# A change to a kernel

A Trainium2 kernel in raw Bass. Each change is traced through the code before it is run; then its result is given, and at the end why.

## The inputs

From the reference program:

~~~python
kernel_name = 'mk_metaformer_d2_conv_nchw256_r4_7bec02'
~~~

The reference program's inputs, by name, type and shape:

~~~text
x: float32 [16, 64, 16, 16]
L0_conv_w_qkv: float32 [768, 64]
L0_conv_w_out: float32 [64, 256]
L0_conv_b_out: float32 [64]
L0_ffn_W_gat: float32 [64, 16]
L0_ffn_att_src: float32 [4, 4]
L0_ffn_att_dst: float32 [4, 4]
L0_ffn_b_gat: float32 [16]
L0_ffn_ln_gamma: float32 [16]
L0_ffn_ln_beta: float32 [16]
L0_ffn_W1: float32 [4, 64, 128]
L0_ffn_b1: float32 [4, 128]
L0_ffn_W2: float32 [4, 128, 64]
L0_ffn_b2: float32 [4, 64]
L0_ffn_edge_index: int32 [2, 262144]
L1_conv_W_qkv: float32 [384, 64]
L1_conv_W_out: float32 [64, 128]
L1_conv_b_out: float32 [64]
L1_conv_g_norm: float32 [64]
L1_conv_g_out: float32 [64]
L1_ffn_Wg: float32 [64, 8]
L1_ffn_bg: float32 [8]
L1_ffn_W1: float32 [8, 64, 256]
L1_ffn_b1: float32 [8, 256]
L1_ffn_W2: float32 [8, 256, 64]
L1_ffn_b2: float32 [8, 64]
~~~

## The kernel

This version passes the check below. Parts that the changes do not touch are left out, as marked.

~~~python
import math
from contextlib import ExitStack
import concourse.bass as bass
from concourse import mybir
F32 = mybir.dt.float32
BF16 = mybir.dt.bfloat16
F16 = mybir.dt.float16
FP8 = mybir.dt.float8e4
I32 = mybir.dt.int32
ALU = mybir.AluOpType
ACT = mybir.ActivationFunctionType
X = mybir.AxisListType.X
RMAX = bass.bass_isa.ReduceOp.max
P = 128
B, C, HW = 16, 64, 256
NODES = B * HW
NT = NODES // P
QT = 8
NQ = NT // QT
# ... lines 20 to 23 left out
NE1, HID1 = 8, 256
NH1 = HID1 // P
RING = 12
# ... lines 27 to 41 left out
NPART = 3
# ... lines 43 to 46 left out
FV = F0 + HEADS
# ... lines 48 to 83 left out
def metaformer(nc, ins, table_s, table_d, out):
    (x, w_qkv0, w_out0, b_out0, W_gat, att_src, att_dst, b_gat, ln_gamma, ln_beta, W1_0, b1_0, W2_0, b2_0,
     edges, w_qkv1, w_out1, b_out1, g_norm, g_out, Wg, bg, W1_1, b1_1, W2_1, b2_1) = ins
    with ExitStack() as ctx:
# ... lines 88 to 90 left out
        def sem(name):
            if name not in sems:
                sems[name] = ctx.enter_context(nc.semaphore(name))
            return sems[name]
        PS = ctx.enter_context(nc.psum_tensor("PS", [P, 8, 512], F32))
# ... lines 96 to 111 left out
        mhalf = sb("mhalf", [P, QT])
        bst = sb("bst", [P, NT, 6])
# ... lines 114 to 119 left out
        b1r1 = sb("b1r1", [NE1 * NH1, P])
        wkvT0 = sb("wkvT0", [P, 512])
        wqkvT1 = sb("wqkvT1", [P, 384])
        cols = sb("cols", [P, 3 * C + NE0 + NE1 * NH1])
# ... lines 124 to 132 left out
        b2x3 = sb("b2x3", [3 * NE1, C])
        b2s = sb("b2s", [C + 3 * NE1, 3, C], BF16)
# ... lines 135 to 137 left out
        wg = sb("wg", [P, NE1])
        bgb = sb("bgb", [P, NE1])
# ... lines 140 to 143 left out
        xt = sb("xt", [P, NT, C])
        xn = sb("xn", [P, NT, C])
        sq = sb("sq", [P, NT, C])
        num = sb("num", [P, 2, NT, FV])
        red = sb("red", [P, 8, NT])
        xq = sb("xq", [P, NODES // 2])
# ... lines 150 to 153 left out
        oute = sb("oute", [P, NT, NE0, C])
# ... lines 155 to 157 left out
        ekt = big[:, 2048:4096].rearrange("p (a t n) -> p a t n", a=2, t=QT)
# ... lines 159 to 169 left out
        pairs = sq[:, :, :].rearrange("p t c -> p (t c)")[:, 0:2 * P].rearrange("p (k n) -> p k n", k=2)
        acc_s = big[0:FM, 0:NV]
        rings = [big[:, 512 * k:512 * (k + 1)] for k in range(8)] + [wide[:, 4096 + 512 * k:4096 + 512 * (k + 1)]
                                                                     for k in range(RING - 8)]
        words = wide[:, NT * NE0 * C - 4 * HC:].bitcast(I32).rearrange("p (k n) -> p k n", k=4)
        ob = big[:, 4096:6144]
        gT = wide[0:C + 3 * NE1, 6144:7168].bitcast(BF16)
# ... lines 177 to 182 left out
        w1_1 = keys[:, 0:NE1 * HID1]
        w2_1 = big2[:, :].rearrange("p (e k n) -> p e k n", e=NE1, k=NH1)
# ... lines 185 to 200 left out
        tab_s = sb("tab_s", [P, NT, FS])
        tab_d = sb("tab_d", [P, NT, FD])
# ... lines 203 to 222 left out
        parts = msg[:, :].rearrange("p (a j k f) -> p a j k f", a=2, k=NPART, f=FV)
        bounds = msg[:, 0:4 * GC].bitcast(I32).rearrange("p (a c) -> p a c", a=2)
        pick = msg[0:C + 3 * NE1, 0:NE1 * P].rearrange("p (e n) -> p e n", e=NE1)
        gparts = msg[:, NE1 * P:NE1 * P + NT * 3 * NE1].rearrange("p (t a e) -> p t a e", t=NT, a=3)
        nod = sb("nod", [P, 6, NT, HEADS])
        dres = nod[:, 5, :, :].rearrange("p (t u) h -> p t u h", u=2)
        sc = iota_v[:, :].bitcast(F32).rearrange("p (k t e) -> p k t e", k=4, t=NT)
        rows_d = nc.dram_tensor("rows_dram", (GC, P), BF16, kind="Internal").ap()
        deal_d = nc.dram_tensor("deal_dram", ((CC + 1) * 2 * P,), F32, kind="Internal").ap()
        hid0 = xn[:, 0:XT0 * NE0 // C, :].rearrange("p t c -> p (t c)").rearrange("p (e n) -> p e n", e=NE0)
        block = ctx.enter_context(nc.Block())
        def hidden_bank(m):
# ... lines 235 to 242 stand in the diff
            return PS[:, (0, 1, 4, 5)[u % 4], :]
        def qe(u):
            return big[:, 4096 + 512 * (u % 4):4096 + 512 * (u % 4 + 1)].rearrange("p (k d) -> p k d", d=HEAD_DIM)
        def half_rows(h):
            return slice(C * h, C * (h + 1))
        def rounds_before(stage):
            return NQ * ("ln3r", "ln4").index(stage)
        def chunks_before(stage):
            return NQ * ("ln0", "ln1", "ln2").index(stage)
        def units_before(L):
            return 2 * NQ if L == "c1" else 0
# ... lines 254 to 259 stand in the diff
        def bc(ap, axis, n):
            a = ap.unsqueeze(axis)
            shape = list(a.shape)
            shape[axis] = n
            return a.broadcast_to(shape)
        def one_hot_of(n, j):
            a, b = SPANS[EB * n + j]
            at = (n % 2) * half + j * SPAN_MAX
            return one_v[:, at:at + b - a]
        def row_turned(k):
# ... lines 270 to 275 left out
        def row(v, n=P):
            return v.unsqueeze(0).broadcast_to([n, v.shape[0]])
        @block.sync
        def _(sp):
            ei = edges.rearrange("a (p n) -> p a n", p=P)
            for h in range(2):
                sp.dma_start(xq[half_rows(h), :].rearrange("c (b n) -> c b n", b=B),
# ... lines 283 to 311 left out
            for dst, src in (
                (b2x3[0:NE1, :], b2_1), (b2x3[NE1:2 * NE1, :], b2_1), (b2x3[2 * NE1:, :], b2_1),
                (wg[0:C, :], Wg), (wg[C:P, :], Wg), (bgb[:, :], row(bg)),
# ... lines 315 to 345 left out
            sp.dma_start(last[:, :], table_s[NODES - 1:NODES, :].broadcast_to([P, FS])).then_inc(sem("last_in"), 16)
# ... lines 347 to 356 left out
            for tile in (pick, b2s):
                sp.dma_start(tile[gate_rows(1), :, :], tile[gate_rows(0), :, :]).then_inc(sem("spread_rows_in"), 16)
            sp.wait_ge(sem("sums_read"), 1)
            for h in range(2):
                sp.dma_start(w1_1[C * h:C * (h + 1), :].rearrange("p (e n) -> p e n", e=NE1),
# ... lines 362 to 364 left out
            for p in range(4):
                sp.wait_ge(sem("y_made"), p + 1)
# ... lines 367 to 372 left out
        def _(pool):
# ... lines 374 to 401 left out
            def split_weights():
# ... lines 403 to 407 left out
                def split(src, n, parts, r0, r1):
                    split_step(nc.gpsimd.tensor_copy(parts[0], src))
                    split_step(nc.gpsimd.tensor_tensor(r0, src, parts[0], ALU.subtract))
                    split_step(nc.gpsimd.tensor_copy(parts[1], r0))
# ... lines 412 to 422 left out
            def inverse_roots(stage, scale, eps):
                for q in range(NQ):
# ... lines 425 to 427 left out
                    nc.gpsimd.tensor_tensor(r, var, mhalf[:, 0:QT], ALU.pow).then_inc(sem("ln_rstd"), 1)
# ... lines 429 to 469 left out
            nc.gpsimd.memset(pick[gate_rows(0), :, :], 0.0).then_inc(sem("pick_steps"), 1)
# ... lines 471 to 480 left out
        def _(act):
# ... lines 482 to 491 left out
            def last_quarter(stage):
                act.wait_ge(sem(f"{stage}_root"), 1)
                for t in range(QT * (NQ - 1), NT):
                    ins = nc.scalar.activation(xn[:, t, :], xt[:, t, :], ACT.Identity, scale=red[:, 3, t:t + 1],
                                               bias=red[:, 6, t:t + 1])
# ... lines 497 to 499 left out
            nc.scalar.copy(wkvT0[:, :], PS[:, 4, :]).then_inc(sem("weights_made"), 1)
            nc.scalar.copy(wqkvT1[:, :], PS[:, 5, 0:384]).then_inc(sem("weights_made"), 1)
            nc.scalar.copy(cols[:, 0:3 * C], PS[:, 6, 0:3 * C]).then_inc(sem("weights_made"), 1)
            nc.scalar.copy(cols[:, 3 * C:], PS[:, 6, 3 * C:3 * C + NE0 + NE1 * NH1]).then_inc(sem("weights_made"), 1)
            def channel_major(stage, scale=None):
                for k in range(NQ):
                    act.wait_ge(sem("cm_turned"), chunks_before(stage) + k + 1)
                    src = PS[:, 6 + k % 2, :]
                    dst = xq[:, 512 * k:512 * (k + 1)]
                    if scale is None:
                        ins = nc.scalar.copy(dst, src)
# ... lines 511 to 513 left out
            def pixel_softmax(L, G, yscale=1.0):
                N = NQ * G
                for u in range(N + 1):
                    v = u - 1
                    if u >= 1:
# ... lines 519 to 521 left out
                        nc.scalar.copy(ekt[:, v % 2, 4:8, :], PS[:, 5, :].rearrange("p (t n) -> p t n", n=P))\
                            .then_inc(sem("att_ekt_a"), 1)
                    if u < N:
                        q, g = u // G, u % G
# ... lines 526 to 528 left out
                        for b in range(QB):
                            nc.scalar.activation(ek[:, u % 2, HW * b:HW * (b + 1)].rearrange("p (a n) -> p a n", a=2),
                                                 PS[:, 2 * (u % 2):2 * (u % 2) + 2, P * b:P * (b + 1)],
                                                 ACT.Exp, bias=nmx[:, u, b:b + 1],
                                                 accum_out=ksum[:, g, QB * q + b:QB * q + b + 1])\
                                .then_inc(sem("att_kexp"), 1)
                    if u >= 1:
                        q, g = v // G, v % G
# ... lines 537 to 546 left out
            for k, (a, b) in enumerate(KT):
                nc.scalar.copy(dealt[0:b - a, k, :].rearrange("p (a n) -> p a n", a=2),
                               bc(PS[0:b - a, 5, P * k:P * (k + 1)], 1, 2)).then_inc(sem("keys_copied"), 1)
            for h in range(2):
                act.wait_ge(sem("c0_mmade"), h + 1)
                nc.scalar.copy(MT[:, 8 * h:8 * (h + 1), :], PS[:, 6 + h, :].rearrange("p (b n) -> p b n", n=C))\
                    .then_inc(sem("c0_mt"), 1)
            act.wait_ge(sem("keys_turned"), 2)
            nc.scalar.copy(mixed, PS[:, 5, 0:CC]).then_inc(sem("keys_copied"), 1)
            def row_copy(k):
                a, b = SLABS[k]
                act.wait_ge(sem("row_turned"), k + 1)
                nc.scalar.copy(rowT[0:b - a, k, :], row_turned(k)).then_inc(sem("row_copied"), 1)
# ... lines 560 to 564 left out
            for k in range(2):
                nc.scalar.copy(tab_s.rearrange("p (i h) f -> p h i f", h=2)[:, k, :, :], scores[k][:, :, 0:FS]).then_inc(sem("tab_s_made"), 1)
            for k in range(2):
                nc.scalar.copy(tab_d.rearrange("p (i h) f -> p h i f", h=2)[:, k, :, 0:HEADS], scores[k][:, :, FS:W24])\
                    .then_inc(sem("tab_d_made"), 1)
            row_copy(0)
            def edge_exps(i, b):
                act.wait_ge(sem("edge_scores"), i + 1)
                act.wait_ge(sem("const0"), 4)
                nc.scalar.activation(exps[:, b, :, :], es[:, 2, :, :], ACT.Exp).then_inc(sem("edge_exps"), 1)
            def message_part(i, b, k):
                act.wait_ge(sem("values_made" if k == 0 else "first_rests"), i + 1)
                nc.scalar.copy(parts[:, b, :, k, :], vrest[:, :, :] if k else val[:, b, :, :]).then_inc(sem(f"part{k}"), 1)
# ... lines 578 to 581 left out
            def expert_out(m):
                act.wait_ge(sem("o0_made"), m + 1)
                nc.scalar.copy(wide[:, NE0 * C * m:NE0 * C * (m + 1)],
                               PS[:, 6 + m % 2, 0:NE0 * C]).then_inc(sem("oute_made"), 1)
            def count_copy(k, dst, src):
                act.wait_ge(sem("counts"), k + 1)
                nc.scalar.copy(dst, src).then_inc(sem("counts_copied"), 1)
# ... lines 589 to 600 left out
            for n in range(NBLK):
# ... lines 602 to 612 left out
                if n in (3, 5):
                    k = (n - 3) // 2
                    act.wait_ge(sem("node_scores"), k + 1)
                    nc.scalar.activation(nod[:, 2 + k, :, :], nod[:, k, :, :], ACT.Exp).then_inc(sem("node_exps"), 1)
# ... lines 617 to 629 left out
            nc.scalar.copy(acc_s[:, 0:NV // 2], PS[0:FM, 0:2, :].rearrange("p a n -> p (a n)")).then_inc(sem("acc_a"), 1)
            act.wait_ge(sem("gate_in0"), 1)
            nc.scalar.activation(sc[:, 2, :, 0:NE0], sc[:, 1, :, 0:NE0], ACT.Exp).then_inc(sem("gate_exp0"), 1)
            last_quarter("ln2")
            channel_major("ln2", gn1[:, 0:1])
            for u in range(8 + 1):
                if u < 8:
                    act.wait_ge(sem("q_shifted"), u + 1)
                    nc.scalar.activation(qe(u), qe(u), ACT.Exp).then_inc(sem("q_exp"), 1)
                if u >= 1:
                    act.wait_ge(sem("q_turned"), u)
                    nc.scalar.copy(qc[:, 512 * (u - 1):512 * u], PS[:, 2 + (u - 1) % 2, :]).then_inc(sem("qc_made"), 1)
            pixel_softmax("c1", 1, gn1[:, 0:1])
            squares("ln3r")
# ... lines 644 to 650 stand in the diff
                    act.wait_ge(sem("h1_used"), (m - RING) // 4 * 4 + 4)
# ... lines 652 to 672 stand in the diff
            pe.wait_ge(sem("ident_made"), 1)
            pe.wait_ge(sem("x_in"), 32)
            for q in range(NQ):
                if q >= 2:
                    pe.wait_ge(sem("xt_made"), q - 1)
                for i in range(QT // 2):
                    ins = tr(PS[:, q % 2, P * i:P * (i + 1)], xq[:, 512 * q + P * i:512 * q + P * (i + 1)], ident[:, :])
                ins.then_inc(sem("xt_turned"), 1)
            pe.wait_ge(sem("conv_weights_in"), 160)
            for g in range(4):
                ins = tr(PS[:, 4, P * g:P * (g + 1)], wkv0[:, g, :, :].rearrange("p k c -> p (k c)"), ident[:, :])
            ins.then_inc(sem("weights_turned"), 1)
            for g in range(3):
                ins = tr(PS[:, 5, P * g:P * (g + 1)], wqkv1[:, g, :, :].rearrange("p k c -> p (k c)"), ident[:, :])
            ins.then_inc(sem("weights_turned"), 1)
            for g in range(2):
                tr(PS[:, 6, C * g:C * (g + 1)], wo0[:, P * g:P * (g + 1)], ident[0:C, 0:C])
            tr(PS[:, 6, 2 * C:3 * C], wo1[:, :], ident[0:C, 0:C])
            tr(PS[:, 6, 3 * C:3 * C + NE0], b1r0[:, :], ident[0:NE0, 0:NE0])
            n1 = NE1 * NH1
            tr(PS[:, 6, 3 * C + NE0:3 * C + NE0 + n1], b1r1[:, :], ident[0:n1, 0:n1]).then_inc(sem("weights_turned"), 1)
            def channel_major(stage, first):
                for k in range(NQ):
                    if k < NQ - 1:
# ... lines 697 to 701 left out
                    elif k == 0:
                        first()
                    for i in range(4):
                        t = QT * k + 2 * i
                        ins = tr(PS[:, 6 + k % 2, P * i:P * (i + 1)], xn[:, t:t + 2, :].rearrange("p a c -> p (a c)"),
                                 ident[:, :])
                    ins.then_inc(sem("cm_turned"), 1)
            def keys_of(L, G, wk, stage, u):
                q, g = u // G, u % G
# ... lines 711 to 713 left out
                for h in range(2):
                    r = half_rows(h)
                    ins = mm(PS[:, 2 * (u % 2) + h, :], wk(g)[r, :], xq[r, 512 * q:512 * (q + 1)],
                             start=True, stop=True)
                ins.then_inc(sem("att_kmade"), 1)
            def context_of(L, G, u):
                q, g = u // G, u % G
# ... lines 721 to 723 left out
                for i in range(QT):
                    ins = tr(PS[:, 4 + i // 4, P * (i % 4):P * (i % 4 + 1)], ek[:, u % 2, P * i:P * (i + 1)], ident[:, :])
# ... lines 726 to 730 left out
                for j in range(QB // 2):
                    for s in range(2):
                        for h in range(2):
                            i = 2 * (2 * j + h) + s
                            ins = mm(PS[half_rows(h), 6, P * j:P * (j + 1)], xn[:, QT * q + i, :], ekt[:, u % 2, i, :],
                                     start=(s == 0), stop=(s == 1), skip_group_check=True)
                ins.then_inc(sem("att_ymade"), 1)
            def attention(L, G, wk, wv, wo, stage, after=lambda u: None):
                N = NQ * G
                for u in range(N + 3):
                    if u < N:
                        keys_of(L, G, wk, stage, u)
                    if 1 <= u <= N:
                        context_of(L, G, u - 1)
                    if 2 <= u <= N + 1:
                        q, g = (u - 2) // G, (u - 2) % G
# ... lines 747 to 749 left out
                        mm(PS[:, 7, :], wv(g), Ys[L == "c1"][:, g, QB * q:QB * (q + 1), :].rearrange("c b n -> c (b n)"),
                           start=True, stop=True).then_inc(sem("att_cmade"), 1)
                    if u >= 3:
                        q, g = (u - 3) // G, (u - 3) % G
                        pe.wait_ge(sem("att_ctx"), units_before(L) + u - 2)
                        if u > N:
                            pe.wait_ge(sem("att_t"), units_before(L) + u - 3)
                        for b in range(QB):
                            ins = mm(PS[:, 4, C * b:C * (b + 1)], ctxT[:, g, QB * q + b, :], wo[:, g, :],
# ... lines 759 to 764 left out
            def keys_dealt(u):
                if u == 8:
                    pe.wait_ge(sem("top_found"), CC // TOP)
                    for k, (a, b) in enumerate(KT):
                        ins = tr(PS[0:b - a, 5, P * k:P * (k + 1)], keys[:, a:b], ident[:, :])
# ... lines 770 to 774 left out
            for h in range(2):
                for g in range(2):
                    for k in range(2):
                        ins = mm(PS[half_rows(k), 6 + h, :], wq0[:, g, :],
# ... lines 779 to 783 left out
            for k, (a, b) in enumerate(KT):
                ins = tr(PS[:, 5, a:b], dealt_in[0:b - a, k, :], ident[0:b - a, 0:b - a])
# ... lines 786 to 788 left out
            for k in range(NQ // 2):
                for h in range(2):
                    mm(PS[:, 2 * k + h, :].rearrange("p (t c) -> p t c", c=C), ones[:, :], bc(b2bias[:, NE0 * C:], 1, QT),
                       start=True, stop=False, skip_group_check=True)
                for i in range(QT):
                    b = QT * k + i
                    for h in range(2):
                        r = half_rows(h)
                        ins = mm(PS[:, 2 * k + h, C * i:C * (i + 1)], xq[r, P * b:P * (b + 1)], MT[r, b, :],
                                 start=False, stop=True, skip_group_check=True)
                ins.then_inc(sem("c0_out"), 1)
            def row_turn(k):
                a, b = SLABS[k]
                pe.wait_ge(sem("rows_ready"), k + 1)
                tr(row_turned(k), rowb[:, a:b], ident_b[:, :]).then_inc(sem("row_turned"), 1)
            channel_major("ln1", lambda: None)
            pe.wait_ge(sem("cm_xc"), chunks_before("ln1") + NQ)
            pe.wait_ge(sem("wgat_made"), 2)
            W24 = FS + HEADS
            for t in range(NT):
                i, r = t // 2, half_rows(t % 2)
                ins = mm(PS[:, t % 2, W24 * i:W24 * (i + 1)], xq[r, P * i:P * (i + 1)], wgat[r, :],
# ... lines 811 to 814 left out
            def d_gather(n):
# ... lines 816 to 819 left out
                for j in range(EB):
                    o = PS[:, 4, SLOT * j:SLOT * j + 2 * HEADS * (t1 - t0)]
                    for k in range(NPART):
                        ins = mm(o, hiT[n % RH][:, P * j:P * (j + 1)],
# ... lines 824 to 843 left out
            def histogram(c):
                pe.wait_ge(sem("planes_made"), 32 * (c + 1))
                for q in range(HC // 2):
                    ins = mm(count_acc, codes[:, 0, q, :], codes[:, 1, q, :],
                             start=False, stop=False, skip_group_check=True)
                if c == NHC - 1:
                    ins = mm(count_acc, zeros[:, 0:P], zeros[:, 0:P], start=False, stop=True)
                ins.then_inc(sem("counts" if c == NHC - 1 else "planes_used"), 1)
            def hidden0(k):
# ... lines 853 to 855 left out
                elif g >= 1:
                    pe.wait_ge(sem("oute_made"), OT * g)
                for h in range(2):
                    r, n = half_rows(h), XT0 // 2
                    ins = mm(PS[:, 6 + h, 0:n], w1_0[r, e, :], xq[r, n * g:n * (g + 1)], start=True, stop=True)
                ins.then_inc(sem("h0_made"), 1)
            def second0(m):
# ... lines 863 to 867 left out
                mm(o, ones[:, :], b2bias[:, 0:NE0 * C], start=True, stop=False, skip_group_check=True)
                at = XT0 // 2 * (i % 2) + P * (i // 2)
                for e in range(NE0):
                    ins = mm(o[:, C * e:C * (e + 1)], hid0[:, e, at:at + P], w2_0[:, e, :],
# ... lines 872 to 886 left out
            for k in range(4):
                mm(PS[0:FM, k, :], zeros[:, 0:FM], zeros[:, :], start=True, stop=False)
            mm(count_acc, zeros[:, 0:P], zeros[:, 0:P], start=True, stop=False)
# ... lines 890 to 899 left out
            for n in range(NBLK):
# ... lines 901 to 910 left out
                if n == NHC:
                    pe.wait_ge(sem("counts_copied"), 1)
                    mm(count_turned, pairs[:, 0, :], digit_row[:, :, :].rearrange("p a n -> p (a n)"),
                       start=True, stop=True).then_inc(sem("counts"), 1)
                if n == NHC + 1:
                    pe.wait_ge(sem("counts_copied"), 2)
                    by_digit = pairs[:, 1, :].rearrange("p (a t u) -> p a u t", a=2, u=2)
                    for u in range(2):
                        for a in range(2):
                            ins = mm(count_nodes[C * u:C * (u + 1), :], digit_row[:, a, :], by_digit[:, a, u, :],
# ... lines 921 to 932 left out
            for k in range(4):
                ins = mm(PS[0:FM, k, :], zeros[:, 0:FM], zeros[:, :], start=False, stop=True)
# ... lines 935 to 938 left out
            for j in range(NVT):
                ins = mm(PS[:, 4 + j // 8, FU * (j % 8):FU * (j % 8 + 1)], acc_s[:, P * j:P * (j + 1)], fold[:, :],
# ... lines 941 to 943 left out
            for q in range(NQ):
                pe.wait_ge(sem("oute_gated"), q + 1)
                for e in range(NE0):
                    ins = mm(PS[:, q, :].rearrange("p (t c) -> p t c", c=C), ident[:, :],
                             oute[:, QT * q:QT * (q + 1), e, :], start=(e == 0), stop=(e == NE0 - 1))
                ins.then_inc(sem("oute_summed"), 1)
            channel_major("ln2", lambda: None)
            for w in range(NQ + 1):
                if w < NQ:
# ... lines 953 to 955 left out
                    for i in range(4):
                        for h in range(2):
                            r, t = half_rows(h), 4 * w + i
                            ins = mm(queries(2 * w + h)[:, P * i:P * (i + 1)], xq[r, P * t:P * (t + 1)], wqkvT1[r, 0:P],
# ... lines 960 to 962 left out
                if w >= 1:
                    for v in (2 * w - 2, 2 * w - 1):
# ... lines 965 to 967 left out
                        for i in range(4):
                            ins = tr(PS[:, 2 + v % 2, P * i:P * (i + 1)],
# ... lines 970 to 972 left out
            def output1(q):
                pe.wait_ge(sem("att_t"), units_before("c1") + q + 1)
                pe.wait_ge(sem("att_kexp"), QB * units_before("c1") + QB * NQ)
                for i in range(QT):
                    t = QT * q + i
                    at = 512 * (2 * q + i % 2) + P * (i // 2)
                    ins = mm(PS[:, q, C * i:C * (i + 1)], qc[:, at:at + P], T[:, 0, t // 2, :], start=True, stop=True)
                ins.then_inc(sem("c1_out"), 1)
            attention("c1", 1, lambda g: wqkvT1[:, P:2 * P], lambda g: wqkvT1[0:C, 2 * P:3 * P], woT1, "ln2",
                      after=lambda u: output1(u - NQ) if u >= NQ else None)
            output1(NQ - 1)
            for q in range(NQ + 1):
                if q < NQ:
# ... lines 986 to 1001 stand in the diff
                if m >= 4:
                    pe.wait_ge(sem("h1_gelu"), m - 3)
                r = slice(C * (n % 2), C * (n % 2 + 1))
                mm(hidden_bank(m), w1_1[r, P * k:P * (k + 1)], xq[r, 512 * (n // 2):512 * (n // 2 + 1)],
                   start=True, stop=True).then_inc(sem("h1_made"), 1)
            def spread(G):
                if G >= 1:
                    pe.wait_ge(sem("h1_gated"), 4 * G)
                for h in range(2):
                    n, k = tokens_chunk(4 * G + h)
                    pe.wait_ge(sem("gT_made"), n // 2 + 1)
# ... lines 1013 to 1019 stand in the diff
                    for h in range(2):
                        mm(PS[C * h:C * (h + 1), 5 + p % 2, P * i:P * (i + 1)], xt[:, QT * p + 2 * i + h, :], ident[:, :],
                           start=(i == 0), stop=False, skip_group_check=True)
                for j in range(3):
                    for h in range(2):
                        n = 2 * p + h
                        mm(PS[C * h:C * (h + 1), 5 + p % 2, :], b2s[gate_rows(h), j, :], gates_of(n),
                           start=False, stop=False, skip_group_check=True)
            def second1(m):
                n, k = tokens_chunk(m)
                p, h = n // 2, n % 2
# ... lines 1031 to 1041 stand in the diff
                             gparts[:, QT * k + i, :, :].rearrange("p a e -> p (a e)"), ident_b[:, :])
# ... lines 1043 to 1051 stand in the diff
                pe.wait_ge(sem("h1_gated"), 4 * G + 4)
                if 4 * G + 4 < M1:
                    spread(G + 1)
                for m in range(4 * G, 4 * G + 4):
# ... lines 1056 to 1063 stand in the diff
            steps = [0]
            def then(ins):
                steps[0] += 1
                ins.then_inc(sem("dve_steps"), 1)
                dve.wait_ge(sem("dve_steps"), steps[0])
            for g in range(4):
                s = slice(32 * g, 32 * g + 32)
                if g == 0:
                    then(V.memset(blocks[:, :], 0.0))
                ins = V.memset(blocks[s, s], 1.0)
            then(ins)
# ... lines 1075 to 1115 left out
            def keep_spans(a, b):
                s, above, below = srt[:, a:b], dec[:, 0, a:b], dec[:, 1, a:b]
                then(V.tensor_tensor(above, s, bounds[:, 0, a:b], ALU.is_gt))
# ... lines 1119 to 1121 left out
                V.tensor_tensor(far[:, a:b], s, keys[:, a:b], ALU.subtract).then_inc(sem("far_made"), 1)
            def decode(k0, a, b):
                k, kept = dec[:, 0, a:b], dec[:, 1, a:b]
                ki, w, u = deci[:, 0, a:b], deci[:, 1, a:b], deci[:, 2, a:b]
                yield V.tensor_scalar(kept, k0, 0.5, None, ALU.is_gt)
                yield V.tensor_scalar(ki, k0, -1.0, 0.0, ALU.add, ALU.max)
                yield V.tensor_scalar(w, ki, P - 1, 5, ALU.bitwise_and, ALU.logical_shift_left)
                yield V.tensor_scalar(u, ki, 7, NT - 1, ALU.logical_shift_right, ALU.bitwise_and)
# ... lines 1130 to 1135 left out
                yield V.tensor_scalar(side[:, a:b, 0], u, 0.5, None, ALU.is_lt)
# ... lines 1137 to 1153 left out
            def sums(q, src, stage):
                T8 = slice(QT * q, QT * (q + 1))
                then(V.tensor_reduce(red[:, 0, T8], src[:, T8, :], X, ALU.add))
                then(V.tensor_scalar(red[:, 1, T8], red[:, 0, T8], -1.0 / C, None, ALU.mult))
                V.tensor_tensor(xn[:, T8, :], src[:, T8, :], bc(red[:, 1, T8], 2, C), ALU.add)\
                    .then_inc(sem("ln_centred"), 1)
            def scaled(q, stage, signal):
                T8 = slice(QT * q, QT * (q + 1))
                dve.wait_ge(sem("ln_rstd"), rounds_before(stage) + q + 1)
                V.tensor_tensor(xn[:, T8, :], xn[:, T8, :], bc(red[:, 3, T8], 2, C), ALU.mult)\
                    .then_inc(sem(signal), 1)
            def layer_norm(stage, ready, after=None):
                for q in range(NQ):
                    ready(q)
                    sums(q, xt, stage)
                for q in range(NQ):
# ... lines 1170 to 1179 left out
            def norm_of_tiles(stage, ready, scale, eps):
                for q in range(NQ):
                    ready(q)
                    for t in range(QT * q, QT * (q + 1)):
                        ins = V.bn_stats(bst[:, t, :], xt[:, t, :])
                then(ins)
                odd, less, var, r, h, tmp, bias = (red[:, k, :] for k in range(7))
                V.tensor_tensor(less, bst[:, :, 1], bst[:, :, 4], ALU.add)
                V.tensor_tensor(var, bst[:, :, 2], bst[:, :, 5], ALU.add)
                then(V.tensor_tensor(odd, bst[:, :, 1], bst[:, :, 4], ALU.subtract))
# ... lines 1190 to 1193 left out
                inverse_root(var, r, h, tmp)
                V.tensor_tensor(bias, less, r, ALU.mult).then_inc(sem(f"{stage}_root"), 1)
                for q in range(NQ - 1):
                    T8 = slice(QT * q, QT * (q + 1))
                    then(V.tensor_tensor(xn[:, T8, :], xt[:, T8, :], bc(less[:, T8], 2, C), ALU.add))
                    V.tensor_tensor(xn[:, T8, :], xn[:, T8, :], bc(r[:, T8], 2, C), ALU.mult)\
# ... lines 1200 to 1203 left out
            fold_hi = sq[:, :, :].rearrange("p t c -> p (t c)")[:, 0:EC // 2]
            def edge_keys(k):
                if k == 0:
                    V.tensor_scalar(live, src_i, float(NODES - 1) - 0.5, None, ALU.is_lt)
                    then(V.tensor_scalar(key2, dst_i, NV - 0.5, -float((NODES - 1) * NODES), ALU.is_gt, ALU.mult))
                elif k == 1:
                    then(V.scalar_tensor_tensor(out=rows, in0=dst_i, scalar=float(2 * NODES), in1=key2, op0=ALU.mult,
                                                op1=ALU.add))
                elif k == 2:
                    then(V.scalar_tensor_tensor(out=rows, in0=src_i, scalar=1.0, in1=rows, op0=ALU.add, op1=ALU.add))
                elif k == 3:
# ... lines 1215 to 1223 left out
            def pixel_attention(L, G, between=lambda u, late: None):
                N = NQ * G
                for u in range(N + 3):
# ... lines 1227 to 1246 left out
                    if u >= 3:
# ... lines 1248 to 1255 left out
                        V.tensor_tensor(T[:, g, QB * q:QB * (q + 1), :],
                                        PS[:, 4, 0:QB * C].rearrange("p (b n) -> p b n", n=C),
                                        bc(r, 2, C), ALU.mult).then_inc(sem("att_t"), 1)
# ... lines 1259 to 1347 left out
            def scores(r, ad, guard, done):
# ... lines 1349 to 1351 left out
                V.tensor_tensor(e3, e2, guard, ALU.subtract).then_inc(sem("edge_scores"), 1)
            def values(i, r, b, sides, done):
# ... lines 1354 to 1356 left out
                V.tensor_tensor(v[:, :, :, 0:F0].rearrange("p j u (h e) -> p j u h e", e=NE0),
                                bc(gs[:, r, :, HEADS:FS].rearrange("p j (h e) -> p j h e", e=NE0), 2, 2),
                                bc(v[:, :, :, F0:FV], 4, NE0), ALU.mult).then_inc(sem("values_made"), 1)
                dve.wait_ge(sem("values_made"), i + 1)
            def first_rest(i, b):
                dve.wait_ge(sem("part0"), i + 1)
                V.tensor_tensor(vrest[:, :, :], val[:, b, :, :], parts[:, b, :, 0, :], ALU.subtract)\
                    .then_inc(sem("first_rests"), 1)
            def second_rest(i, b):
                dve.wait_ge(sem("first_rests"), i + 1)
                dve.wait_ge(sem("part1"), i + 1)
                V.tensor_tensor(parts[:, b, :, 2, :], vrest[:, :, :], parts[:, b, :, 1, :], ALU.subtract)\
                    .then_inc(sem("st_made"), 1)
            def digit_planes(c):
# ... lines 1371 to 1377 left out
                for k in range(4):
                    V.tensor_tensor(words[:, k, :], ones_i[:, :].broadcast_to([P, HC]), words[:, k, :],
# ... lines 1380 to 1390 left out
            def node_scores(k):
                if k:
                    dve.wait_ge(sem("last_in"), 16)
                a = tab_s[:, :, 0:HEADS] if k == 0 else bc(last[:, 0:HEADS], 1, NT)
# ... lines 1395 to 1408 left out
            then(V.tensor_tensor(nod[:, 4, :, :], tab_d[:, :, 0:HEADS], bc(gmax[:, 1, :], 1, NT), ALU.add))
# ... lines 1410 to 1413 left out
            for n in range(NBLK):
# ... lines 1415 to 1435 left out
                if n == NHC:
                    dve.wait_ge(sem("far_made"), 2)
                    V.tensor_reduce(flagf[:, 0:1], keys[:, GC:2 * GC + CC + EC], X, ALU.max).then_inc(sem("rest_max"), 1)
            dve.wait_ge(sem("rest_all"), 1)
            V.tensor_scalar(flagi[:, :], flagf[:, 1:2], 0.5, None, ALU.is_gt).then_inc(sem("flag_made"), 1)
# ... lines 1441 to 1479 left out
            then(V.scalar_tensor_tensor(out=nod[:, 3, :, :], in0=nod[:, 3, :, :], scalar=0.25, in1=bc(cnt[:, :], 2, HEADS),
# ... lines 1481 to 1490 left out
            then(V.tensor_tensor(by_head(num[:, 1, :, 0:F0]), by_head(h_self), bc(nod[:, 2, :, :], 3, NE0), ALU.mult))
            then(V.tensor_tensor(num[:, 0, :, 0:F0], num[:, 0, :, 0:F0], num[:, 1, :, 0:F0], ALU.add))
            then(V.tensor_tensor(by_head(num[:, 1, :, 0:F0]), by_head(bc(h_last, 1, NT)), bc(nod[:, 3, :, :], 3, NE0),
# ... lines 1494 to 1498 left out
            then(V.reciprocal(nod[:, 4, :, :], num[:, 0, :, F0:FV]))
            then(V.tensor_tensor(by_head(num[:, 0, :, 0:F0]), by_head(num[:, 0, :, 0:F0]), bc(nod[:, 4, :, :], 3, NE0),
                                 ALU.mult))
            agg = num[:, 0, :, 0:F0]
            tmp = num[:, 1, :, 0:F0]
            then(V.tensor_tensor(agg, agg, bc(gat_rows[:, 0, :], 1, NT), ALU.add))
            then(V.tensor_reduce(red[:, 0, :], agg, X, ALU.add))
            then(V.tensor_scalar(red[:, 1, :], red[:, 0, :], -1.0 / F0, None, ALU.mult))
            then(V.tensor_tensor(agg, agg, bc(red[:, 1, :], 2, F0), ALU.add))
            then(V.tensor_tensor(tmp, agg, agg, ALU.mult))
            then(V.tensor_reduce(red[:, 0, :], tmp, X, ALU.add))
            then(V.tensor_scalar(red[:, 2, :], red[:, 0, :], 1.0 / F0, LN_EPS, ALU.mult, ALU.add))
            inverse_root(red[:, 2, :], red[:, 3, :], red[:, 4, :], red[:, 5, :])
            then(V.tensor_tensor(agg, agg, bc(red[:, 3, :], 2, F0), ALU.mult))
            then(V.tensor_tensor(agg, agg, bc(gat_rows[:, 1, :], 1, NT), ALU.mult))
# ... lines 1514 to 1520 stand in the diff
                    sj = s[:, :, j:j + 1]
                    ins = V.tensor_tensor(over[:, :, 0:j + 1, j], sj.broadcast_to([P, NT, j + 1]), s[:, :, 0:j + 1],
                                          ALU.is_gt)
                    if j + 1 < N:
                        ins = V.tensor_tensor(over[:, :, j + 1:, j], sj.broadcast_to([P, NT, N - 1 - j]),
                                              s[:, :, j + 1:], ALU.is_ge)
                then(ins)
                then(V.tensor_reduce(sc[:, 3, :, 0:N], over, X, ALU.add))
                then(V.tensor_reduce(red[:, 4, :], s, X, ALU.max))
                V.tensor_tensor(sc[:, 1, :, 0:N], s, bc(red[:, 4, :], 2, N), ALU.subtract).then_inc(sem(f"gate_in{n}"), 1)
                dve.wait_ge(sem(f"gate_exp{n}"), 1)
                then(V.scalar_tensor_tensor(out=sc[:, 2, :, 0:N], in0=sc[:, 3, :, 0:N], scalar=1.5,
                                            in1=sc[:, 2, :, 0:N], op0=ALU.is_lt, op1=ALU.mult))
                then(V.tensor_reduce(red[:, 5, :], sc[:, 2, :, 0:N], X, ALU.add))
# ... lines 1535 to 1546 stand in the diff
            for q in range(NQ):
                T8 = slice(QT * q, QT * (q + 1))
                V.tensor_tensor(oute[:, T8, :, :], oute[:, T8, :, :], bc(sc[:, 3, T8, 0:NE0], 3, C), ALU.mult)\
                    .then_inc(sem("oute_gated"), 1)
            def add_experts(q):
                T8 = slice(QT * q, QT * (q + 1))
                dve.wait_ge(sem("oute_summed"), q + 1)
                then(V.tensor_tensor(xt[:, T8, :], xt[:, T8, :], PS[:, q, :].rearrange("p (t c) -> p t c", c=C), ALU.add))
            dve.wait_ge(sem("layer1_weights_in"), 160)
            then(V.tensor_scalar(gn1[:, :], gn1[:, :], float(C) ** 0.5, None, ALU.mult))
            then(V.tensor_scalar(go1[:, :], go1[:, :], float(C) ** 0.5, None, ALU.mult))
            norm_of_tiles("ln2", add_experts, 1.0 + RMS_EPS / C, RMS_EPS * LN_C_EPS)
            for u in range(8 + 1):
                if u < 8:
# ... lines 1561 to 1564 left out
                    top = red[:, 4, 16 * (u % 2):16 * (u % 2) + 16]
                    then(V.tensor_reduce(top, src, X, ALU.max))
                    V.tensor_tensor(qe(u), src, bc(top, 2, HEAD_DIM), ALU.subtract).then_inc(sem("q_shifted"), 1)
                if u >= 1:
                    dve.wait_ge(sem("q_exp"), u)
                    then(V.tensor_reduce(red[:, 5, 0:16], qe(u - 1), X, ALU.add))
                    then(V.reciprocal(red[:, 6, 0:16], red[:, 5, 0:16]))
                    V.tensor_tensor(qe(u - 1), qe(u - 1), bc(red[:, 6, 0:16], 2, HEAD_DIM), ALU.mult)\
                        .then_inc(sem("q_soft"), 1)
            pixel_attention("c1", 1)
            for q in range(NQ):
                dve.wait_ge(sem("c1_out"), q + 1)
                T8 = slice(QT * q, QT * (q + 1))
                V.tensor_tensor(xn[:, T8, :], PS[:, q, :].rearrange("p (t c) -> p t c", c=C),
                                bc(bo1[:, :], 1, QT), ALU.add).then_inc(sem("ln_centred"), 1)
            def add_attention1(q):
                scaled(q, "ln3r", "z_scaled")
                dve.wait_ge(sem("z_scaled"), q + 1)
                T8 = slice(QT * q, QT * (q + 1))
# ... lines 1584 to 1599 stand in the diff
            for m in range(8 * NE1 * NH1):
                dve.wait_ge(sem("h1_gelu"), m + 1)
# ... lines 1602 to 1609 stand in the diff
            lambda: V.scalar_tensor_tensor(out=tmp, in0=tmp, scalar=SLOPE, in1=tmp, op0=ALU.mult, op1=ALU.max),
            lambda: V.tensor_tensor(dst, tmp, guard, ALU.subtract))
_INS = ['x', 'L0_conv_w_qkv', 'L0_conv_w_out', 'L0_conv_b_out', 'L0_ffn_W_gat', 'L0_ffn_att_src', 'L0_ffn_att_dst',
        'L0_ffn_b_gat', 'L0_ffn_ln_gamma', 'L0_ffn_ln_beta', 'L0_ffn_W1', 'L0_ffn_b1', 'L0_ffn_W2', 'L0_ffn_b2',
        'L0_ffn_edge_index', 'L1_conv_W_qkv', 'L1_conv_W_out', 'L1_conv_b_out', 'L1_conv_g_norm', 'L1_conv_g_out',
        'L1_ffn_Wg', 'L1_ffn_bg', 'L1_ffn_W1', 'L1_ffn_b1', 'L1_ffn_W2', 'L1_ffn_b2']
def kernel(**inputs):
    import numpy as _np
    import concourse.bacc as _bacc
    from concourse.bass_utils import run_bass_kernel_spmd as _run
# ... lines 1620 to 1631 left out
~~~

## The check

Each version is built for the chip and then run in the instruction-level simulator with its race detector on. The run must end, and the outputs must be finite and agree with the reference within bounds. A version can fail by a data race, a semaphore race, a deadlock, NaN or inf, wrong values, a read of memory that it has not written, or a refusal by the build. The simulator fills memory that was never written with NaN and refuses most reads of bytes that still belong to an earlier tile. The race detector takes semaphore waits and drains, with what follows from them, as order. Queue order serves between TensorE's matmuls and transposes, except in the row-tile case below; on another engine it does not order a compute instruction's write after an earlier compute instruction's read, whatever the distance. It also counts as data races, when nothing orders them, two engines on one PSUM bank and 32-partition quadrant, reads included; two matmuls from different row tiles of one tiling mode into one bank and quadrant; and two Pool instructions in which different Q7 cores both read or both write the same 16 partitions, the cores being counted from each operand's start partition. A wait on an engine's compute instruction covers its earlier compute instructions. Most reads of SBUF or PSUM bytes last written under another tensor's name are refused, padding included.

## Change 1, to the kernel above

~~~diff
--- before.py
+++ after.py
@@ -235,8 +235,10 @@
             return PS[:, (0, 1, 2, 7)[m % 4], :]
         def gate_rows(h):
             return slice(C * h, C * h + 3 * NE1)
+        def logits_of(q):
+            return PS[:, 3:5, :] if q == 0 else PS[:, 5:7, :]
         def gates_turned(k, h):
-            return PS[gate_rows(h), 6, 0:P * QT // 4].bitcast(BF16)
+            return PS[gate_rows(h), (6, 6, 5, 6)[k], 0:P * QT // 4].bitcast(BF16)
         def gates_of(n):
             return gT[gate_rows(n % 2), 512 * (n // 2):512 * (n // 2 + 1)]
         def queries(u):
@@ -254,6 +256,7 @@
         def ffn0_half(n):
             s = n + 3
             return (s // 2, s % 2) if s < 2 * G0 else (None, None)
+        PAIR = 4 * NE1
         def tokens_chunk(m):
             p, e, j, h = m // (2 * NE1 * NH1), m % (2 * NE1 * NH1) // (2 * NH1), m % (2 * NH1) // 2, m % 2
             return 2 * p + h, NH1 * e + j
@@ -644,7 +647,7 @@
             squares("ln4")
             for q in range(NQ):
                 act.wait_ge(sem("xq_turned"), q + 1)
-                nc.scalar.copy(xq[:, 512 * q:512 * (q + 1)], PS[:, 5 + q % 3, :]).then_inc(sem("xq_made"), 1)
+                nc.scalar.copy(xq[:, 512 * q:512 * (q + 1)], hidden_bank(q)).then_inc(sem("xq_made"), 1)
             def hidden_gelu(m):
                 act.wait_ge(sem("h1_made"), m + 1)
                 if m >= RING:
@@ -652,21 +655,25 @@
                 n, k = tokens_chunk(m)
                 nc.scalar.activation(rings[m % RING], hidden_bank(m), ACT.Gelu,
                                      bias=b1c1[:, k:k + 1]).then_inc(sem("h1_gelu"), 1)
-            for m in range(RING):
-                hidden_gelu(m)
-                if m == 1:
-                    act.wait_ge(sem("gate_in1"), 1)
-                    nc.scalar.activation(sc[:, 2, :, :], sc[:, 1, :, :], ACT.Exp).then_inc(sem("gate_exp1"), 1)
+            def gate_exp(q):
+                act.wait_ge(sem("gate_in1"), q + 1)
+                T8 = slice(QT * q, QT * (q + 1))
+                nc.scalar.activation(sc[:, 2, T8, :], sc[:, 1, T8, :], ACT.Exp).then_inc(sem("gate_exp1"), 1)
             def turned_gates(k):
                 act.wait_ge(sem("g_turned"), k + 1)
                 for h in range(2):
                     ins = nc.scalar.copy(gT[gate_rows(h), 512 * k:512 * (k + 1)], gates_turned(k, h))
                 ins.then_inc(sem("gT_made"), 1)
-            turned_gates(0)
-            for m in range(RING, 8 * NE1 * NH1):
+            gate_exp(0)
+            for m in range(8 * NE1 * NH1):
                 hidden_gelu(m)
-                if m - RING in (3, 7, 11):
-                    turned_gates((m - RING + 1) // 4)
+                if m == 3:
+                    turned_gates(0)
+                p, i = m // PAIR, m % PAIR
+                if i == 20 and p + 1 < NQ:
+                    gate_exp(p + 1)
+                if m >= PAIR and i == 3:
+                    turned_gates(p)
         @block.tensor
         def _(pe):
             mm, tr = nc.tensor.matmul, nc.tensor.transpose
@@ -986,16 +993,16 @@
                     pe.wait_ge(sem("ln4_xn"), q + 1)
                     for i in range(4):
                         t = QT * q + 2 * i
-                        ins = tr(PS[:, 5 + q % 3, P * i:P * (i + 1)], xn[:, t:t + 2, :].rearrange("p a c -> p (a c)"),
+                        ins = tr(hidden_bank(q)[:, P * i:P * (i + 1)], xn[:, t:t + 2, :].rearrange("p a c -> p (a c)"),
                                  ident[:, :])
                     ins.then_inc(sem("xq_turned"), 1)
                 if q >= 1:
                     pe.wait_ge(sem("xq_made"), q)
                     for t in range(QT * (q - 1), QT * q):
                         r, i = slice(C * (t % 2), C * (t % 2 + 1)), t // 2
-                        ins = mm(PS[:, 3 + t % 2, NE1 * i:NE1 * (i + 1)], xq[r, P * i:P * (i + 1)], wg[r, :],
+                        ins = mm(logits_of(q - 1)[:, t % 2, NE1 * i:NE1 * (i + 1)], xq[r, P * i:P * (i + 1)], wg[r, :],
                                  start=True, stop=True)
-            ins.then_inc(sem("logits_made"), 1)
+                    ins.then_inc(sem("logits_made"), 1)
             pe.wait_ge(sem("experts1_in"), 48)
             def hidden1(m):
                 n, k = tokens_chunk(m)
@@ -1013,7 +1020,7 @@
                     mm(PS[:, 3 + h, :], pick[gate_rows(h), k // NH1, :], gates_of(n), start=True, stop=True)\
                         .then_inc(sem("g_spread"), 1)
             def pair_bias(p):
-                pe.wait_ge(sem("gT_made"), 4 if p >= 1 else 1)
+                pe.wait_ge(sem("gT_made"), p + 1)
                 if p >= 2:
                     pe.wait_ge(sem("y_made"), p - 1)
                 for i in range(4):
@@ -1031,11 +1038,12 @@
                 mm(PS[C * h:C * (h + 1), 5 + p % 2, :], w2_1[:, k // NH1, k % NH1, :], rings[m % RING],
                    start=False, stop=(k == NE1 * NH1 - 1), skip_group_check=True).then_inc(sem("h1_used"), 1)
             M1 = 8 * NE1 * NH1
-            for m in range(RING):
-                hidden1(m)
             def turn_gates(k):
-                if k >= 1:
-                    pe.wait_ge(sem("gT_made"), k)
+                pe.wait_ge(sem("gates1"), k + 1)
+                if k == 0:
+                    pe.wait_ge(sem("logits_read"), NQ)
+                elif k >= 2:
+                    pe.wait_ge(sem("y_made"), k - 1)
                 for i in range(QT):
                     h = i % 2
                     ins = tr(gates_turned(k, h)[:, P * (i // 2):P * (i // 2 + 1)],
@@ -1043,9 +1051,12 @@
                 ins.then_inc(sem("g_turned"), 1)
             pe.wait_ge(sem("ident_b_made"), 1)
             pe.wait_ge(sem("spread_rows_in"), 32)
-            pe.wait_ge(sem("gates1"), 1)
-            turn_gates(0)
-            spread(0)
+            for m in range(RING):
+                if m == 4:
+                    turn_gates(0)
+                elif m == 6:
+                    spread(0)
+                hidden1(m)
             for G in range(M1 // 4):
                 if G % (NE1) == 0:
                     pair_bias(G // NE1)
@@ -1056,8 +1067,8 @@
                     second1(m)
                 for m in range(4 * G + RING, min(4 * G + RING + 4, M1)):
                     hidden1(m)
-                if G < 3:
-                    turn_gates(G + 1)
+                if G % NE1 == 5 and G // NE1 + 1 < NQ:
+                    turn_gates(G // NE1 + 1)
         @block.vector
         def _(dve):
             V = nc.vector
@@ -1514,7 +1525,7 @@
             then(V.tensor_tensor(agg, agg, bc(gat_rows[:, 2, :], 1, NT), ALU.add))
             then(V.tensor_reduce(sc[:, 0, :, 0:NE0], agg.rearrange("p t (h e) -> p t e h", e=NE0), X, ALU.add))
             then(V.tensor_scalar(sc[:, 0, :, 0:NE0], sc[:, 0, :, 0:NE0], 1.0 / HEADS, None, ALU.mult))
-            def gates(n, N, tmp, parts=False):
+            def gates(n, N, tmp):
                 s = sc[:, 0, :, 0:N]
                 over = tmp.rearrange("p (t e j) -> p t e j", e=N, j=N)
                 for j in range(N):
@@ -1535,12 +1546,6 @@
                 then(V.reciprocal(red[:, 6, :], red[:, 5, :]))
                 g = sc[:, 3, :, 0:N]
                 then(V.tensor_tensor(g, sc[:, 2, :, 0:N], bc(red[:, 6, :], 2, N), ALU.mult))
-                if parts:
-                    then(V.tensor_copy(gparts[:, :, 0, :], g))
-                    then(V.tensor_tensor(sc[:, 1, :, :], g, gparts[:, :, 0, :], ALU.subtract))
-                    then(V.tensor_copy(gparts[:, :, 1, :], sc[:, 1, :, :]))
-                    V.tensor_tensor(gparts[:, :, 2, :], sc[:, 1, :, :], gparts[:, :, 1, :], ALU.subtract)\
-                        .then_inc(sem("gates1"), 1)
             gate_tmp = num[:, :, :, :].rearrange("p a t f -> p (a t f)")
             gates(0, NE0, gate_tmp[:, 0:512])
             dve.wait_ge(sem("oute_made"), NT)
@@ -1584,16 +1589,60 @@
                 then(V.tensor_tensor(sq[:, T8, :], xn[:, T8, :], bc(go1[:, :], 1, QT), ALU.mult))
                 then(V.tensor_tensor(xt[:, T8, :], xt[:, T8, :], sq[:, T8, :], ALU.add))
             layer_norm("ln4", add_attention1)
-            dve.wait_ge(sem("logits_made"), 1)
-            by_parity = sc[:, 0, :, :].rearrange("p (i h) e -> p h i e", h=2)
-            for h in range(2):
-                ins = V.tensor_tensor(by_parity[:, h, :, :],
-                                      PS[:, 3 + h, 0:NE1 * NT // 2].rearrange("p (i e) -> p i e", e=NE1),
-                                      bc(bgb[:, :], 1, NT // 2), ALU.add)
-                if h == 0:
+            def logits_in(q):
+                dve.wait_ge(sem("logits_made"), q + 1)
+                i4 = slice(4 * q, 4 * (q + 1))
+                by_parity = sc[:, 0, :, :].rearrange("p (i h) e -> p h i e", h=2)
+                for h in range(2):
+                    ins = V.tensor_tensor(by_parity[:, h, i4, :],
+                                          logits_of(q)[:, h, 0:NE1 * NT // 2].rearrange("p (i e) -> p i e", e=NE1)[:, i4, :],
+                                          bc(bgb[:, :], 1, NT // NQ // 2), ALU.add)
+                    if h == 0:
+                        then(ins)
+                ins.then_inc(sem("logits_read"), 1)
+                dve.wait_ge(sem("logits_read"), q + 1)
+            def over(q):
+                return sq[:, QT * q:QT * (q + 1), :].rearrange("p t (e j) -> p t e j", j=NE1)
+            def rank_column(q, j):
+                s = sc[:, 0, QT * q:QT * (q + 1), :]
+                sj = s[:, :, j:j + 1]
+                ins = V.tensor_tensor(over(q)[:, :, 0:j + 1, j], sj.broadcast_to([P, QT, j + 1]), s[:, :, 0:j + 1],
+                                      ALU.is_gt)
+                if j + 1 < NE1:
+                    ins = V.tensor_tensor(over(q)[:, :, j + 1:, j], sj.broadcast_to([P, QT, NE1 - 1 - j]),
+                                          s[:, :, j + 1:], ALU.is_ge)
+                if j == NE1 - 1:
                     then(ins)
-            then(ins)
-            gates(1, NE1, sq[:, :, :].rearrange("p t c -> p (t c)"), parts=True)
+            def gate_input(q):
+                T8 = slice(QT * q, QT * (q + 1))
+                s = sc[:, 0, T8, :]
+                then(V.tensor_reduce(sc[:, 3, T8, :], over(q), X, ALU.add))
+                then(V.tensor_reduce(red[:, 4, T8], s, X, ALU.max))
+                V.tensor_tensor(sc[:, 1, T8, :], s, bc(red[:, 4, T8], 2, NE1), ALU.subtract)\
+                    .then_inc(sem("gate_in1"), 1)
+            def gate_weights(q):
+                T8 = slice(QT * q, QT * (q + 1))
+                dve.wait_ge(sem("gate_exp1"), q + 1)
+                then(V.scalar_tensor_tensor(out=sc[:, 2, T8, :], in0=sc[:, 3, T8, :], scalar=1.5, in1=sc[:, 2, T8, :],
+                                            op0=ALU.is_lt, op1=ALU.mult))
+                then(V.tensor_reduce(red[:, 5, T8], sc[:, 2, T8, :], X, ALU.add))
+                then(V.reciprocal(red[:, 6, T8], red[:, 5, T8]))
+                then(V.tensor_tensor(sc[:, 3, T8, :], sc[:, 2, T8, :], bc(red[:, 6, T8], 2, NE1), ALU.mult))
+            def gate_parts(q):
+                T8 = slice(QT * q, QT * (q + 1))
+                g, rest = sc[:, 3, T8, :], sc[:, 1, T8, :]
+                then(V.tensor_copy(gparts[:, T8, 0, :], g))
+                then(V.tensor_tensor(rest, g, gparts[:, T8, 0, :], ALU.subtract))
+                then(V.tensor_copy(gparts[:, T8, 1, :], rest))
+                V.tensor_tensor(gparts[:, T8, 2, :], rest, gparts[:, T8, 1, :], ALU.subtract).then_inc(sem("gates1"), 1)
+            logits_in(0)
+            for j in range(NE1):
+                rank_column(0, j)
+            gate_input(0)
+            gate_weights(0)
+            gate_parts(0)
+            for q in range(1, NQ):
+                logits_in(q)
             def last_sum(p):
                 dve.wait_ge(sem("h1_used"), 4 * NE1 * (p + 1))
                 V.tensor_copy(ob[:, 512 * p:512 * (p + 1)], PS[:, 5 + p % 2, :]).then_inc(sem("y_made"), 1)
@@ -1602,8 +1651,18 @@
                 dve.wait_ge(sem("g_spread"), 2 * (m // 4) + m % 2 + 1)
                 h = rings[m % RING]
                 V.tensor_tensor(h, h, PS[:, 3 + m % 2, :], ALU.mult).then_inc(sem("h1_gated"), 1)
-                if m >= 4 * NE1 and m % (4 * NE1) == 12:
-                    last_sum(m // (4 * NE1) - 1)
+                p, i = m // PAIR, m % PAIR
+                if p >= 1 and i == 12:
+                    last_sum(p - 1)
+                if p + 1 < NQ:
+                    if i < NE1:
+                        rank_column(p + 1, i)
+                    elif i == NE1:
+                        gate_input(p + 1)
+                    elif i == 22:
+                        gate_weights(p + 1)
+                    elif i == 23:
+                        gate_parts(p + 1)
             last_sum(3)
 def leaky_steps(V, dst, tmp, a, b, guard):
     return (lambda: V.tensor_tensor(tmp, a, b, ALU.add),
~~~

### Trace

1. The diff, hunk by hunk.
 - `logits_of(q)`: banks 3 and 4 for q = 0, banks 5 and 6 for q = 1..3. `gates_turned(k, h)`: banks 6, 6, 5, 6. `PAIR = 4 * NE1` = 32.
 - ACT: the `xq` copies read `hidden_bank(q)` (banks 0, 1, 2, 7). `gate_exp(q)` runs per quarter, and `turned_gates(k)` moves to m = 3, 35, 67, 99.
 - PE: the `xq` transposes go to `hidden_bank(q)`, logits go to `logits_of`, and `logits_made` rises per quarter to 4. `pair_bias` waits for `gT_made` p+1. `turn_gates` gets new waits and new places.
 - DVE: `gates` loses `parts`. New: `logits_in`, `over` in `sq`, `rank_column`, `gate_input`, `gate_weights`, `gate_parts`, and semaphore `logits_read`. Quarters 1..3 of the gates are interleaved with the h1 gating loop.

2. Banks 0, 1, 2, 7 for the transposes. Do they meet older readers? Banks 0..2 held `c1_out`, which DVE reads with signal `ln_centred` before the `ln4` norm. The transposes wait for `ln4_xn` q+1, which lies behind that norm. Bank 7 held the attention context, whose result fed `att_t` and then `c1_out`. Afterwards `hidden1(0..3)` overwrites these banks on PE behind `pe.wait_ge(sem("xq_made"), q)` with q up to 4, so the ACT copies are covered.

3. Logits on PE by loop trip:
 - q = 0: tr0.
 - q = 1: tr1, then logits 0 into banks 3/4, `logits_made` = 1.
 - q = 2: tr2, then logits 1 into banks 5/6, count 2.
 - q = 3: tr3 (`xq_turned` = 4), then logits 2 into banks 5/6, count 3.
 - q = 4: waits `xq_made` 4, then logits 3 into banks 5/6, count 4.
 Row tiles: even t uses rows 0-63 and the first bank, odd t rows 64-127 and the second, so the two row tiles never share a bank. Columns `NE1 * i` with i = 4q..4q+3 match DVE's `i4` slice. PE has no wait on `logits_read` anywhere in this loop.

4. DVE reads. `logits_in(0)` waits for count 1 and reads banks 3/4, while PE may be writing banks 5/6: disjoint. Then come the ranks, `gate_input(0)`, `gate_weights(0)`, `gate_parts(0)`, and `logits_in(1)`. That waits only `dve.wait_ge(sem("logits_made"), q + 1)`, that is 2, and reads banks 5 and 6 over all partitions.

5. Is logits 2 or 3 ordered before that read by some other path? The one PE-derived candidate is `gate_weights(0)`, which waits for `gate_exp1` >= 1. `gate_exp(0)` stands on ACT after the four `xq` copies, and the last copy waits for `xq_turned` 4. That increment belongs to tr3, which precedes logits 2 in PE's stream. The chain therefore covers logits 0 and 1 and stops short of logits 2 and 3.
 No hidden GELU stands in front of `gate_exp(0)`, so `h1_made` adds nothing. The `then` waits concern DVE itself.

6. The opposite direction: could DVE's read of quarter 1 be ordered before logits 2? PE waits there for `ln4_xn` 4 and `xq_made` 3, then for `xq_made` 4. None of these follows `logits_in(1)`. The first PE wait on DVE's reads is `pe.wait_ge(sem("logits_read"), NQ)` in `turn_gates(0)`, after all logits matmuls.
 So DVE's read of banks 5/6 for quarter 1 is unordered with PE's writes for quarters 2 and 3, and the read for quarter 2 (count 3) is unordered with logits 3. The columns are disjoint, but the Trainium skill's PSUM page says that two engines on one bank and quadrant collide even at disjoint columns.

7. Would the long gate work of quarter 0 close this? It makes an actual overlap in time unlikely, since logits 2 and 3 are short. Elapsed time is no semaphore, however, and the check takes only waits and drains as order.

8. `turn_gates` and banks 5/6. k = 0 waits for `logits_read` 4, so bank 6 is free, and banks 3/4 are free for `spread(0)`. k = 1 at G = 5 writes bank 6 again; ACT's read of k = 0 is covered by `gT_made` 1 in `spread`. `pair_bias(1)` in bank 6 waits for `gT_made` 2. k = 2 at G = 13 writes bank 5 after `y_made` 1, while pair 1 accumulates in bank 6. k = 3 at G = 21 writes bank 6 after `y_made` 2, while pair 2 is in bank 5. `pair_bias(2)` and `pair_bias(3)` wait for `gT_made` 3 and 4. No accumulation group is cut.

9. Could the new waits form a cycle? PE at m = 4 needs `gates1` 1 and `logits_read` 4; DVE reaches both without hidden work. ACT's `turned_gates(0)` follows `hidden_gelu(3)`, whose matmul precedes `turn_gates(0)`.
 Middle trip p = 1: `turn_gates(1)` at G = 5 comes after second1 up to m = 23 and hidden1 up to 4·5+15 = 35. It needs `gates1` 2, which DVE gives at m = 23. ACT waits for `g_turned` 2 after GELU 35, whose ring wait is `(35-12)//4*4+4` = 24 uses, met by then.
 `gate_exp(1)` at ACT m = 20 needs DVE past i = 8; the ring wait of GELU 20 is 12 uses, already beyond that. DVE at i = 22 needs `gate_exp1` 2, and GELU 22 follows it on ACT. Last trip p = 3: `turn_gates(3)` at G = 21 has hidden1 up to 99, and ACT waits after 99. The counts fit.

10. New SBUF uses. `over(q)` is 8·64 = 512 elements, equal to 8·8·8, and its columns j = 0..7 are all written before the reduce; `then` on the last column covers the earlier ones. `rest` reuses `sc[:, 1]` after ACT's read, ordered by `gate_exp1`. `red` slices are per quarter. `gparts` of a quarter is complete before its `gates1` increment. Operands are SBUF, or one PSUM input on DVE, all legal.

11. Weighing. Values, waits and ring counts hold up. The fault is DVE in `logits_in(1)` and `logits_in(2)` on banks 5/6 with only a partial `logits_made` count, against PE's later logits matmuls. It is present on every schedule as a missing order, and it comes before the expert loop. The forecast is a reported data race on a PSUM bank; the remaining doubt is that real timing keeps the accesses well apart.

Verdict before the run: it fails with a data race (chance of passing: 17 in 100).

### Result

The version failed with a data race.

~~~text
PsumBankConflict: PSUM bank conflict (core 0): DVE READ(PS) and the earlier PE WRITE(PS) both use PSUM bank 5, partitions 0-31, and nothing orders them: the earlier instruction is PE instruction #2522 and engine DVE is only synchronized with PE instructions through #2507.
Prior Instruction I-5421 :  PE Matmult out=[dt.float32@PS_set+2680:[[4096, 128], [1, 8]]] in=[dt.float32@wg_set:[[8, 64], [1, 8]], dt.float32@xq_set+1920:[[2048, 64], [1, 128]]] start_tensor_calc=True stop_tensor_calc=True tile_size=(64, 128) tile_position=(0, 0) 
Current Instruction I-8586 : DVE TensorTensor wait:S[logits_made]>=2 out=[dt.float32@iota_v_set+64:[[1024, 128], [16, 4], [1, 8]]] in=[dt.float32@PS_set+2592:[[4096, 128], [1, 32]], dt.float32@bgb_set:[[8, 128], [0, 4], [1, 8]]] op=AluOpType.add  update:S[dve_steps]++1
~~~

## Trying a fix

Steps 4 to 6 found this fault. The message's DVE read, `wait:S[logits_made]>=2` at PS+2592, is quarter 1 in bank 5; PE #2522 at PS+2680 is column 120, token tile 30, of logits 3. A repair must place DVE's later reads behind all four logits groups.

~~~diff
--- before.py
+++ after.py
@@ -1591,5 +1591,5 @@
             layer_norm("ln4", add_attention1)
             def logits_in(q):
-                dve.wait_ge(sem("logits_made"), q + 1)
+                dve.wait_ge(sem("logits_made"), 1 if q == 0 else NQ)
                 i4 = slice(4 * q, 4 * (q + 1))
                 by_parity = sc[:, 0, :, :].rearrange("p (i h) e -> p h i e", h=2)
~~~

Quarters 1 to 3 now read banks 5 and 6 only after PE's last logits matmul, while quarter 0 keeps its early read of banks 3 and 4. PE reaches count 4 with waits on `ln4_xn` and `xq_made` alone, neither of which needs `logits_in(1)`, so no cycle arises. Later users wait for `logits_read` 4. The remaining risk is a second fault in the interleaved gates or bank 5/6 reuse, though the printed counts fit. Chance of passing: 88 in 100.

The patched version passed the check.

The run confirms that one count, `NQ` for quarters 1 to 3, satisfies the check; the patched version was not run on a chip. The patch cures the fault. It gives up DVE reads of quarters 1 and 2 while PE still works on later logits. The "must" in the paragraph before the patch is too strong: PE waits for `logits_read` 2 before logits 2 and 3 before logits 3 would put those writes behind DVE's reads instead, untried.

## Why change 1 failed

The deciding rule, on the skill's PSUM page, goes by bank and quadrant, so disjoint columns do not help. The kernel before the change had one increment and one wait after all logits.

On a chip an overlap would raise `PSUM_COLLISION` and can corrupt the read. ACT's exponential and DVE's gate steps come between, so whether it ever overlaps is not run.

The trace in hindsight. Steps 4 to 6 hold and decided it: the count of 2 for quarter 1, the path through `xq_turned` 4 that stops before logits 2, and no PE wait on DVE's logits reads until `turn_gates(0)`. The message fits that cutoff: eight matmuls for quarter 2 follow #2507, and t = 30 is the seventh of quarter 3. Recounted and sound: 4·5+15 = 35, 24 and 12 ring uses, G = 5, 13, 21, and 99. Step 2's claim that bank 7's result fed `att_t` rests partly on left-out lines. Step 7's timing remark is not run, and the result shows only that the check ignores it. The patched version keeps the gate turns and interleaving of steps 8 and 9, so the check accepts them.

To carry over. When one semaphore wait for a whole PSUM result is split into per-part counts, check for each partial wait whether the producer still writes later parts into the same bank and quadrant with nothing that orders those writes after the read; disjoint columns do not separate them.
